# A change to a kernel

A Trainium2 kernel in raw Bass. Each change is traced through the code before it is run; then its result is given, and at the end why.

## The inputs

From the reference program:

~~~python
kernel_name = 'mk_xattn_seq_d4_seqx_r4_67b0c2'
~~~

The reference program's inputs, by name, type and shape:

~~~text
x: float32 [32, 128, 1024]
ctx_4096: float32 [32, 128, 1024]
mask_Bx1x4096_ff1: float32 [32, 1, 1024]
L0_xattn_W_in: float32 [384, 128]
L0_xattn_b_in: float32 [384]
L0_xattn_W_out: float32 [128, 128]
L0_xattn_b_out: float32 [128]
L1_xattn_W_in: float32 [384, 128]
L1_xattn_b_in: float32 [384]
L1_xattn_W_out: float32 [128, 128]
L1_xattn_b_out: float32 [128]
L2_xattn_W1: float32 [6, 6]
L2_xattn_g1: float32 [6]
L2_xattn_b1: float32 [6]
L2_xattn_W2: float32 [3, 6]
L2_xattn_g2: float32 [3]
L2_xattn_b2: float32 [3]
L2_xattn_W3: float32 [1, 3]
L2_xattn_g3: float32 [1]
L2_xattn_b3: float32 [1]
L3_xattn_W_in: float32 [384, 128]
L3_xattn_b_in: float32 [384]
L3_xattn_W_out: float32 [128, 128]
L3_xattn_b_out: float32 [128]
~~~

## The kernel

This version passes the check below. Parts that the changes do not touch are left out, as marked.

~~~python
import itertools
from contextlib import ExitStack
import numpy as np
import concourse.bass as bass
from concourse import mybir
F32 = mybir.dt.float32
BF16 = mybir.dt.bfloat16
U16 = mybir.dt.uint16
ALU = mybir.AluOpType
ACT = mybir.ActivationFunctionType
AX = mybir.AxisListType
N, C, T = 32, 128, 1024
H, DH, CHUNK = 8, 16, 64
NT = T // 128
K, KP = 30, 32
# ... lines 16 to 20 left out
LAYERS = 3
KEY_BUFS = 3
BPB = 8
BUFS = 2
TURNS = BPB // BUFS
BODY = N // BPB
# ... lines 27 to 29 left out
BODY_D = N // BPD
PAIRS = T // (2 * CHUNK)
BSTEPS = LAYERS * PAIRS
STEPS = BPB * BSTEPS
PASSES = BPB * LAYERS
TILES = BPB * NT
SPAN = STEPS // TILES
# ... lines 37 to 40 left out
SQUARE_AT, SPLIT_AT, MASK_AT = 5, 17, 20
# ... lines 42 to 47 left out
LOW_OUT_AT, LOW_IN_AT = 5, 6
HOT_AT, FETCH_AT, SELECT_AT = 8, 10, 12
# ... lines 50 to 54 left out
GROUPS = 32
NF = NT * GROUPS
HALF_G = GROUPS // 2 * 24
# ... lines 58 to 63 left out
def real(i, r, per):
    return not isinstance(i, int) or 0 <= i * per + r < BODY * per
def uses_of_step(i, s):
    uses = []
    u, w = s // BSTEPS, s // PAIRS
    if real(i, s, STEPS):
        for h in XX_AT.get(s % BSTEPS, ()):
            if real(i, u + 1, BPB):
                uses.append(("xx", u + 1, h))
        part = s % PAIRS - 2
        if part >= 0 and real(i, w + 1, PASSES):
            uses.append((PARTS[part][0], w + 1, PARTS[part][1]))
# ... lines 76 to 93 left out
def use_parity(i, use):
    name, rel, h = use
    at = (1 if not isinstance(i, int) else i) * (BPB if name == "xx" else PASSES) + rel
    return NUMBER[(name, at, h)] % 2
def use_count(i, use, each):
    name, rel, h = use
    per = BPB if name == "xx" else PASSES
    if isinstance(i, int):
# ... lines 102 to 106 left out
def at_least(i, count, before):
    return max(count, before) if isinstance(i, int) else count
def flat(ap):
    return ap.rearrange("p a b -> p (a b)")
START = 1
def start_counts(pool, counts):
    for count in counts:
        pool.sem_inc(count, START)
def attention_and_neighbours(nc, dram, keep):
    with ExitStack() as es:
# ... lines 117 to 121 left out
        def sem(name):
            counts.append(es.enter_context(nc.semaphore(name)))
            return counts[-1]
# ... lines 125 to 135 left out
        iota_p = sb("iota_p", [128, 1])
# ... lines 137 to 148 left out
        v_b = sb("v_b", [128, 2, 16, 128])
        k_bd = sb("k_bd", [128, KEY_BUFS, 4, 512])
# ... lines 151 to 164 left out
        low = sb("low", [128, NT, KP], BF16)
# ... lines 166 to 168 left out
        iota8 = sb("iota8", [128, 8], BF16)
        turns = sb("turns", [128, 2])
        oh_b = sb("oh_b", [128, NF, 8], BF16)
        pts = sb("pts", [128, BUFS, 3 * NT])
        table = sb("table", [128, BUFS, 3, 24], BF16)
        left = sb("left", [128, 2, 24])
        low_all = sb("low_all", [128, 2, GROUPS * 128], BF16)
        picked = sb("picked", [128, 2, GROUPS * 24])
        rel = sb("rel", [128, 3, NT, GROUPS])
        own = sb("own", [128, 3, NT, GROUPS])
        apart = sb("apart", [128, 3, NF])
        sqr = sb("sqr", [128, 3, NF])
        r2 = sb("r2", [128, 2, NF])
        centred = sb("centred", [128, STRIPS, GRAM + 1])
        r2m = centred[:, :, :].rearrange("p j x -> p (j x)")[:, 0:3 * NF].rearrange("p (c f) -> p c f", c=3)
        real_rows = sb("real_rows", [128, 1])
        typical, gram = keep["typical"], keep["gram"]
        sides = sb("sides", [128, 4, NF])
        good = sb("good", [128, 2, NF])
# ... lines 188 to 194 stand in the diff
        G = ps("G", [128, 512])
        SC = ps("SC", [128, 2, 512])
        PT = ps("PT", [128, 512])
        OP = ps("OP", [128, 3, 128])
        GR = OP[:, 2, :]
        consts_in = sem("consts_in")
        zeroed = sem("zeroed")
        ctx_in = [sem(f"ctx_in{u}") for u in range(BUFS)]
        x_in = [sem(f"x_in{u}") for u in range(BUFS)]
        mask_in = [sem(f"mask_in{u}") for u in range(BUFS)]
        by_chunk_in = [sem(f"by_chunk_in{u}") for u in range(BUFS)]
        pj_ready = sem("pj_ready")
        pj_free = [sem(f"pj_free{b}") for b in range(2)]
        squared = sem("squared")
        cols_out = sem("cols_out")
        cols_in = [sem(f"cols_in{u}") for u in range(BUFS)]
        pts_in = [sem(f"pts_in{u}") for u in range(BUFS)]
        pool_split = sem("pool_split")
        dist_row_ready = sem("dist_row_ready")
        mask_row_ready = sem("mask_row_ready")
        keys_in = [sem(f"keys_in{b}") for b in range(KEY_BUFS)]
        bias_ready = sem("bias_ready")
        scored = sem("scored")
# ... lines 218 to 223 left out
        pv_ready = sem("pv_ready")
        o_ready = sem("o_ready")
        y_masked = sem("y_masked")
        added = sem("added")
        stats_ready = sem("stats_ready")
        moments_ready = sem("moments_ready")
        pool_ln = sem("pool_ln")
        rstd_ready = sem("rstd_ready")
        applied = [sem(f"applied{j}") for j in range(2)]
        x2_out = [sem(f"x2_out{u}") for u in range(BUFS)]
        y3_out = sem("y3_out")
        pd_ready = sem("pd_ready")
        pd_copied = sem("pd_copied")
        topped = sem("topped")
        top_step = sem("top_step")
        nbr_out = sem("nbr_out")
        low_step = sem("low_step")
        low_ready = sem("low_ready")
        high_pair = sem("high_pair")
# ... lines 243 to 248 stand in the diff
        hot_ready = sem("hot_ready")
        fetched = sem("fetched")
        picked_ready = sem("picked_ready")
        select_step = sem("select_step")
        selected = sem("selected")
        apart_ready = sem("apart_ready")
        sqr_ready = sem("sqr_ready")
        r2_step = sem("r2_step")
        r2_ready = sem("r2_ready")
        good_ready = sem("good_ready")
        legs_ready = sem("legs_ready")
        sides_ready = sem("sides_ready")
        across_ready = sem("across_ready")
        sign_step = sem("sign_step")
        signs_ready = sem("signs_ready")
        base_ready = sem("base_ready")
        both_ready = sem("both_ready")
        cross_ready = sem("cross_ready")
        turn_ready = sem("turn_ready")
# ... lines 268 to 280 left out
        CONSTS = [(ident, dram["ident"]), (pick3, dram["pick3"]), (two_chunks, dram["two_chunks"]),
                  (neg3, dram["neg3"]), (half_neg, dram["half_neg"]), (pow_half, dram["pow_half"]), (iota_p, dram["iota_p"]), (iota8, dram["iota8"]), (turns, dram["turns"]), (real_rows, dram["real_rows"])]
# ... lines 283 to 286 left out
            eng.wait_ge(arrivals[u % BUFS], START + (i * TURNS + u // BUFS + 1) * 16)
        def all_steps(eng, step):
            for s in range(STEPS):
                step(0, s)
            with eng.Fori(1, BODY - 1) as i:
                for s in range(STEPS):
                    step(i, s)
            for s in range(STEPS):
                step(BODY - 1, s)
            for s in range(TAIL):
                step(BODY, s)
        def place(r):
            return (r // PAIRS) % LAYERS, r // BSTEPS
        def y_half(w):
            return w % 2
        def lagging(i, s, at):
            v, rest_of = divmod(s - BSTEPS - at, BSTEPS)
            return v if rest_of == 0 and real(i, v, BPB) else None
        def lagging_tile(i, s, at):
            v, rest_of = divmod(s - BSTEPS - at, BSTEPS)
# ... lines 307 to 312 stand in the diff
        @block.sync
        def _(sp):
            def mask_by_chunk(u, b):
                chunks = dram["mask"][b].rearrange("o (p two k) -> two o p k", two=2, k=CHUNK)
                for h in range(2):
                    sp.dma_start(by_chunk[32 * h:32 * h + 32, :].rearrange("r (p k) -> r p k", k=CHUNK),
                                 chunks[h].broadcast_to([32, PAIRS, CHUNK])).then_inc(by_chunk_in[u], 16)
            for u in range(BUFS):
                sp.wait_ge(zeroed, START)
                sp.dma_start(ctx[:, u, :], dram["ctx"][u]).then_inc(ctx_in[u], 16)
                if u == 0:
                    for tile, src in CONSTS:
                        sp.dma_start(tile[:, :], src).then_inc(consts_in, 16)
                    for j in range(LAYERS):
                        sp.dma_start(w_in[:, j, :], dram["w_in"][j]).then_inc(consts_in, 16)
                        sp.dma_start(w_out[:, j, :], dram["w_out"][j]).then_inc(consts_in, 16)
                        sp.dma_start(b_in[:, j, :], dram["b_in"][j]).then_inc(consts_in, 16)
                        sp.dma_start(b_out[:, j:j + 1], dram["b_out"][j]).then_inc(consts_in, 16)
                sp.dma_start(mask[:, u, :], dram["mask"][u].broadcast_to([128, T])).then_inc(mask_in[u], 16)
# ... lines 332 to 334 left out
            def columns_out(i, ub):
# ... lines 336 to 339 left out
                sp.wait_ge(table_ready, at_least(i, START + i * BPB + ub - 1, START))
# ... lines 341 to 345 left out
            def columns_in(i, ub):
                sp.wait_ge(cols_out, START + (i * BPB + ub + 1) * 16)
                alone(sp)
                sp.wait_ge(pd_copied, at_least(i, START + i * 2 * TILES + 2 * NT * (ub - 1), START))
                alone(sp)
                sp.dma_start(xcol[:, ub % BUFS, :], dram["half_norms"][i * BPB + ub, 0].rearrange("(t p) -> p t", p=128), allow_slow_non_contiguous=True).then_inc(cols_in[ub % BUFS], 16)
            def keys_of_heads(i, pair):
                w, part = pair // (PAIRS // 2), pair % (PAIRS // 2)
                copied(sp, i, ("k", w, part // 2))
                alone(sp)
                sp.wait_ge(scored, at_least(i, START + i * STEPS + 2 * (pair - KEY_BUFS + 1), START))
                alone(sp)
                for h in range(H):
                    own = slice(DH * h, DH * h + DH)
                    sp.dma_start(k_bd[own, pair % KEY_BUFS, :, h * CHUNK:(h + 1) * CHUNK],
                                 k_t[own, w % 2, part * 4 * CHUNK:(part + 1) * 4 * CHUNK].rearrange("p (c k) -> p c k", k=CHUNK)).then_inc(keys_in[pair % KEY_BUFS], 16)
            sp.wait_ge(zeroed, START + 3)
            for pair in range(KEY_BUFS - 1):
# ... lines 364 to 371 left out
            def step(i, s):
                if real(i, s, STEPS) and s % 2 == 0 and real(i, s // 2 + KEY_BUFS - 1, STEPS // 2):
                    keys_of_heads(i, s // 2 + KEY_BUFS - 1)
                ub = s // BSTEPS + 1
                if real(i, s, STEPS) and real(i, ub, BPB):
                    if s % BSTEPS == COLS_OUT_AT:
                        columns_out(i, ub)
                    if s % BSTEPS == COLS_IN_AT:
                        columns_in(i, ub)
                v = lagging(i, s, 0)
                if v is not None:
# ... lines 383 to 390 left out
                v = lagging(i, s, 1)
                if v is not None and more(i, v):
# ... lines 393 to 395 left out
                v = lagging(i, s, LOW_OUT_AT)
                if v is not None:
# ... lines 398 to 403 left out
                    rows = dram["low"][b].rearrange("t (g q k) -> q g t k", q=4, k=KP)
                    for q in range(4):
                        sp.dma_start(rows[q], low[32 * q:32 * q + 32, :, :]).then_inc(low_out, 16)
                v = lagging(i, s, 6)
                if v is not None:
# ... lines 409 to 414 left out
                    if more(i, v):
                        sp.dma_start(mask[:, v % BUFS, :], dram["mask"][b + BUFS].broadcast_to([128, T])).then_inc(mask_in[v % BUFS], 16)
# ... lines 417 to 419 left out
                v = lagging(i, s, OWN_AT)
                if v is not None:
# ... lines 422 to 424 left out
                    mine = dram["ctx"][b].rearrange("c (t q g) -> c q t g", q=4, g=GROUPS)
                    for c, row in enumerate((0, 2, 1)):
                        for q in range(4):
                            sp.dma_start(own[32 * q:32 * q + 32, c, :, :], mine[row, q:q + 1].broadcast_to([32, NT, GROUPS])).then_inc(own_in, 16)
                v = lagging(i, s, RHO_OUT_AT)
                if v is not None:
# ... lines 431 to 434 left out
                v = lagging(i, s, TYPICAL_AT)
                if v is not None:
# ... lines 437 to 441 left out
                    sp.dma_start(typical[:, :], dram["sph"][0][0, TYPICAL:TYPICAL + 1, 0:1].broadcast_to([128, 1])).then_inc(typical_in, 16)
                v = lagging(i, s, SPH_OUT_AT)
                if v is not None:
# ... lines 445 to 450 left out
            sp.wait_ge(sph_out, START + N * 32)
            sp.wait_ge(rho_out, START + N * 16)
            alone(sp)
            for u in range(BUFS):
                sp.wait_ge(x2_out[u], START + N // BUFS * 16)
            sp.wait_ge(y3_out, START + N * 16)
            sp.wait_ge(nbr_out, START + N * 16)
        @block.tensor
        def _(pe):
# ... lines 460 to 465 left out
                bank = claim(i, ("xx", ub, h))
                landed(pe, ctx_in, i, ub)
                pe.wait_ge(squared, START + i * BPB + ub + 1)
                pe.matmul(bank, half_neg[:, :], sq[:, h * HALF:(h + 1) * HALF], start=True, stop=True).then_inc(pj_ready, 1)
            def projection(i, name, pw, h):
                pu, pj = pw // LAYERS, pw % LAYERS
                landed(pe, ctx_in, i, pu)
                bank = claim(i, (name, pw, h))
                if name != "v":
                    n = "qk".index(name)
                    pe.matmul(bank, w_in[:, pj, n * C:(n + 1) * C], ctx[:, pu % BUFS, h * HALF:(h + 1) * HALF],
                              start=True, stop=True).then_inc(pj_ready, 1)
                    return
                w_v = w_in[:, pj, 2 * C:3 * C].rearrange("p (g e d) -> p e g d", g=4, e=2)
                for m in range(8):
                    t0 = (8 * h + m) * CHUNK
                    for e in range(2):
                        last = pe.matmul(bank[64 * e:64 * e + 64, m * 64:(m + 1) * 64], ctx[:, pu % BUFS, t0:t0 + CHUNK],
                                         w_v[:, e, :, :], start=True, stop=True)
# ... lines 485 to 490 stand in the diff
                pe.wait_ge(picked_ready, START + 2 * tile + e)
# ... lines 492 to 498 stand in the diff
                v = lagging(i, s, GRAM_AT)
                if v is not None:
                    pe.wait_ge(centre_ready, START + i * BPB + v + 1)
                    for j in range(STRIPS):
                        last = pe.matmul(GR[0:GRAM, 0:GRAM + 1], centred[:, j, 0:GRAM], centred[:, j, :], start=False, stop=True, skip_group_check=True)
                    last.then_inc(gram_ready, 1)
            def projected(i, r):
                h = (r % PAIRS) // 4
                bank = claim(i, ("y", r // PAIRS, h))
                pe.wait_ge(o_ready, START + i * STEPS + r + 1)
                pe.matmul(bank, w_out[:, (r // PAIRS) % LAYERS, :], o_t[:, (r // 4) % 2, :], start=True, stop=True).then_inc(pj_ready, 1)
            def step(i, s):
                u, w, p = s // BSTEPS, s // PAIRS, s % PAIRS
                if real(i, s, STEPS):
                    bank = SC[:, s % 2, :]
                    if p == 0:
                        pe.wait_ge(mask_row_ready, START + i * BPB + u + 1)
                        copied(pe, i, ("v", w, 0))
                        copied(pe, i, ("v", w, 1))
                    pe.wait_ge(exped, at_least(i, START + i * STEPS + s - 1, START))
                    pe.wait_ge(keys_in[s // 2 % KEY_BUFS], START + (i * (STEPS // 2 // KEY_BUFS) + s // 2 // KEY_BUFS + 1) * 128)
# ... lines 520 to 522 left out
                    for cols in (slice(0, 256), slice(256, 512)):
                        for ch in range(2):
                            here = slice(toks + ch * CHUNK, toks + (ch + 1) * CHUNK)
                            last = pe.matmul(bank[64 * ch:64 * ch + 64, cols], q_t[:, w % 2, here], k_bd[:, s // 2 % KEY_BUFS, s % 2 * 2 + ch, cols],
                                             start=False, stop=True, skip_group_check=True)
                    last.then_inc(scored, 1)
                for name, rel, h in uses_of_step(i, s):
                    if name == "xx":
                        squares(i, rel, h)
                    elif name != "y":
# ... lines 533 to 549 left out
                if real(i, r, STEPS):
# ... lines 551 to 553 left out
                    for ch in range(2):
                        for g in range(4):
                            last = pe.matmul(OP[32 * g:32 * g + 32, r % 2, ch * CHUNK:(ch + 1) * CHUNK],
                                             v_b[:, (r // PAIRS) % 2, 2 * (r % PAIRS) + ch, 32 * g:32 * g + 32],
                                             prob_t[:, r % 2, g * 128 + ch * CHUNK:g * 128 + (ch + 1) * CHUNK],
                                             start=True, stop=True)
                    last.then_inc(pv_ready, 1)
                elif lagging(i, s, GRAM_AT) is not None:
                    pe.wait_ge(o_ready, START + N * BSTEPS)
# ... lines 563 to 566 left out
                for e in range(2):
                    at = lagging_tile(i, s, FETCH_AT + e)
                    if at is not None:
                        fetch(i, at[0], at[1], e)
            pe.wait_ge(cleared, START + 1)
            pe.matmul(GR[0:GRAM, 0:GRAM + 1], v_b[:, 0, 0, 0:GRAM], v_b[:, 0, 0, 0:GRAM + 1], start=True, stop=True)
# ... lines 573 to 579 left out
        def _(act):
# ... lines 581 to 597 left out
                act.activation(vrow[:, h * HALF:(h + 1) * HALF], bank, ACT.Identity).then_inc(free, 1)
            def projection(i, name, pw, h):
                done = at_least(i, START + i * STEPS + PAIRS * (pw - 1), START)
                if name != "v":
                    act.wait_ge(scored, done)
                    bank, free = produced(i, (name, pw, h))
                    here = slice(h * HALF, (h + 1) * HALF)
                    if name == "q":
                        act.activation(q_t[:, pw % 2, here], bank, ACT.Identity, bias=b_in[:, pw % LAYERS, 0:1]).then_inc(free, 1)
                    else:
                        act.activation(k_t[:, pw % 2, here], bank, ACT.Identity, scale=DH ** -0.5, bias=k_bias[:, pw % LAYERS:pw % LAYERS + 1]).then_inc(free, 1)
                    return
                act.wait_ge(pv_ready, done)
                bank, free = produced(i, (name, pw, h))
                for e in range(2):
                    src = bank[64 * e:64 * e + 64, :].rearrange("p (m d) -> p m d", d=DH)
                    dst = v_b[64 * e:64 * e + 64, pw % 2, 8 * h:8 * h + 8, :].rearrange("p m (g e d) -> p (m g) e d", g=4, e=2)[:, :, e, :]
                    last = act.activation(dst, src, ACT.Identity)
                last.then_inc(free, 1)
# ... lines 617 to 625 stand in the diff
                    square(i, u + 1, False)
                for name, rel, h in uses_of_step(i, s):
                    if name == "xx":
                        squares(i, rel, h)
                    elif name != "y":
                        projection(i, name, rel, h)
                r = s - LAG_Y
                if real(i, r, STEPS) and r % 4 == 3:
                    jj, uu = place(r)
                    h = (r % PAIRS) // 4
                    bank, free = produced(i, ("y", r // PAIRS, h))
                    if h == 0:
                        if jj == 0:
                            act.wait_ge(applied[1], START + i * BPB + uu)
                        elif jj == 1:
                            act.wait_ge(y3_out, START + (i * BPB + uu) * 16)
                        else:
                            act.wait_ge(applied[0], START + i * BPB + uu + 1)
                    act.activation(y_b[:, y_half(r // PAIRS), h * HALF:(h + 1) * HALF], bank, ACT.Identity, bias=b_out[:, jj:jj + 1]).then_inc(free, 1)
                if real(i, s, STEPS) and s % SPAN < 2:
                    tt, h = s // SPAN, s % SPAN
                    act.wait_ge(pd_ready, START + i * 2 * TILES + 2 * tt + h + 1)
                    act.wait_ge(topped, at_least(i, START + i * TILES + tt - DIST_BUFS + 1, START))
# ... lines 649 to 652 left out
                if real(i, s, STEPS):
                    act.wait_ge(maxed, START + i * STEPS + s + 1)
                    act.wait_ge(transposed, at_least(i, START + i * STEPS + s - 3, START))
                    act.wait_ge(recip_ready, at_least(i, START + i * STEPS + s - 1, START))
# ... lines 657 to 661 left out
                if real(i, r, STEPS):
                    act.wait_ge(transposed, START + i * STEPS + r + 1)
                    act.wait_ge(pv_ready, at_least(i, START + i * STEPS + r - 1, START))
                    act.activation(prob_t[:, r % 2, :], PT[:, :], ACT.Identity).then_inc(pt_ready, 1)
                r = s - LAG_PV
                if real(i, r, STEPS):
                    act.wait_ge(pv_ready, START + i * STEPS + r + 1)
                    if r % 4 == 0 and real(i, r - 8, STEPS):
                        act.wait_ge(pj_ready, START + use_count(i, ("y", (r - 8) // PAIRS, ((r - 8) % PAIRS) // 4), 1))
                    act.activation(o_t[:, (r // 4) % 2, (r % 4) * 128:(r % 4 + 1) * 128], OP[:, r % 2, :], ACT.Identity,
                                   bias=b_in[:, (r // PAIRS) % LAYERS, 2:3]).then_inc(o_ready, 1)
                r = s - LAG_LN
                if real(i, r, STEPS) and r % PAIRS == PAIRS - 1 and place(r)[0] < 2:
                    jj, uu = place(r)
                    act.wait_ge(rstd_ready, START + i * 2 * BPB + 2 * uu + jj + 1)
                    act.activation(xb[:, uu % BUFS, :], y_b[:, y_half(r // PAIRS), :], ACT.Identity, scale=rstd[:, jj, 1:2], bias=rstd[:, jj, 2:3]).then_inc(applied[jj], 1)
                for e in range(2):
                    at = lagging_tile(i, s, FETCH_AT + e)
                    if at is not None:
                        tile = (i * BPB + at[0]) * NT + at[1]
                        act.wait_ge(fetched, START + 2 * tile + e + 1)
                        act.wait_ge(selected, at_least(i, START + tile - 1, START))
# ... lines 684 to 694 stand in the diff
                    act.activation(sqr[:, :, :], apart[:, :, :], ACT.Square).then_inc(sqr_ready, 1)
                v = lagging(i, s, ROOT_AT)
                if v is not None:
                    b = i * BPB + v
                    act.wait_ge(r2_ready, START + b + 1)
                    act.wait_ge(rho_out, START + b * 16)
                    act.wait_ge(centre_ready, START + b)
                    act.activation(sides[:, 0:3, :], r2m, ACT.Sqrt).then_inc(sides_ready, 1)
                v = lagging(i, s, ACROSS_AT)
                if v is not None:
                    b = i * BPB + v
                    act.wait_ge(legs_ready, START + b + 1)
                    act.activation(sides[:, 3, :], across, ACT.Abs).then_inc(across_ready, 1)
                    act.activation(signs[:, 0, :], across, ACT.Sign, scale=SIGN_SCALE, bias=turns[:, 0:1]).then_inc(sign_step, 1)
                    act.activation(signs[:, 1, :], legs[:, 1, :], ACT.Sign, scale=SIGN_SCALE, bias=turns[:, 0:1])
                    act.wait_ge(sign_step, START + b + 1)
                    act.activation(left_half, signs[:, 0, :], ACT.Identity, scale=-float(np.pi / 4), bias=turns[:, 1:2]).then_inc(signs_ready, 1)
                v = lagging(i, s, ANGLE_AT)
                if v is not None:
                    act.wait_ge(ratio_ready, START + i * BPB + v + 1)
                    act.wait_ge(sph_out, START + (i * BPB + v) * 32)
                    act.activation(angle[:, :, :], ratio[:, :, :], ACT.Arctan).then_inc(angle_ready, 1)
# ... lines 717 to 723 left out
            act.wait_ge(gram_ready, START + N)
# ... lines 725 to 727 left out
        def _(pool):
            start_counts(pool, counts)
            pool.memset(centred[:, :, :], 0.0).then_inc(cleared, 1)
            pool.memset(v_b[:, 0, :, :], 0.0).then_inc(zeroed, 1)
            pool.memset(v_b[:, 1, :, :], 0.0).then_inc(zeroed, 1)
            pool.memset(k_bd[:, :, :, :], 0.0).then_inc(zeroed, 1)
            pool.wait_ge(consts_in, START + 16 * NCONST)
            def split_row(i, ub, part, prior):
                row = dist_row[:, ub % BUFS, :]
                if prior is None:
# ... lines 738 to 741 left out
                if part == 0:
# ... lines 743 to 748 left out
                if part == 1:
                    last = pool.tensor_tensor(rest[0:96, :], vrow[0:96, :], row[0:96, :], ALU.subtract)
                if part == 2:
                    last = pool.tensor_copy(row[32:64, :], rest[32:64, :])
                if part == 3:
                    last = pool.tensor_copy(row[64:96, :], rest[64:96, :])
                if part == 4:
                    last = pool.tensor_tensor(rest[64:96, :], rest[64:96, :], row[64:96, :], ALU.subtract)
                if part == SPLITS:
# ... lines 758 to 761 left out
                pool.wait_ge(pool_split, START + (i * BPB + ub) * SPLITS + part + 1)
            def step(i, s):
                u = s // BSTEPS
# ... lines 765 to 769 left out
                v = lagging(i, s, BASE_AT)
                if v is not None:
# ... lines 772 to 774 left out
                    pool.tensor_tensor(base[:, :, :], sides[:, 1:3, :], sides[:, 2:4, :], ALU.add).then_inc(base_ready, 1)
                    pool.wait_ge(base_ready, START + b + 1)
                    pool.tensor_tensor(both, base[:, 0, :], base[:, 1, :], ALU.mult).then_inc(both_ready, 1)
                v = lagging(i, s, CROSS_AT)
                if v is not None:
                    b = i * BPB + v
                    for c in range(2):
                        last = pool.tensor_tensor(ratio[:, c, :], legs[:, c, :], base[:, 1 - c, :], ALU.mult)
                    last.then_inc(cross_ready, 1)
                    pool.wait_ge(cross_ready, START + b + 1)
                part = s % BSTEPS - SPLIT_AT
                if real(i, s, STEPS) and 0 <= part <= SPLITS and real(i, u + 1, BPB):
                    split_row(i, u + 1, part, START + i * STEPS + r + 1)
# ... lines 788 to 816 left out
                v = lagging(i, s, TABLE_AT)
                if v is not None:
                    make_table(i, v)
                at = lagging_tile(i, s, SELECT_AT)
                if at is not None:
                    select(i, at[0], at[1])
                features(i, s)
            def make_table(i, v):
# ... lines 825 to 832 left out
                pool.wait_ge(fetched, at_least(i, START + (b - 1) * 2 * NT, START))
                pool.wait_ge(pts_in[v % BUFS], START + (i * TURNS + v // BUFS + 1) * 48)
                alone(pool)
                src, dst = pts[:, v % BUFS, :], table[:, v % BUFS, :, :]
# ... lines 837 to 841 left out
            def select(i, v, t):
# ... lines 843 to 850 left out
                mine = oh_b[:, t * GROUPS:(t + 1) * GROUPS, :].unsqueeze(3).to_broadcast([128, GROUPS, 8, 3])
# ... lines 852 to 858 left out
            def features(i, s):
                v = lagging(i, s, APART_AT)
                if v is not None:
# ... lines 862 to 864 left out
                    pool.tensor_tensor(apart[:, :, :], rel[:, :, :, :].rearrange("p c t g -> p c (t g)"),
                                       own[:, :, :, :].rearrange("p c t g -> p c (t g)"), ALU.subtract).then_inc(apart_ready, 1)
                v = lagging(i, s, R2_AT)
                if v is not None:
                    b = i * BPB + v
                    pool.wait_ge(sqr_ready, START + b + 1)
                    pool.tensor_tensor(r2[:, 1, :], sqr[:, 0, :], sqr[:, 2, :], ALU.add).then_inc(r2_step, 1)
                    pool.wait_ge(r2_step, START + b * R2_LINKS + 1)
                    pool.tensor_tensor(r2[:, 0, :], r2[:, 1, :], sqr[:, 1, :], ALU.add).then_inc(r2_step, 1)
# ... lines 874 to 880 left out
                    pool.tensor_tensor(r2m[:, 1, :], r2m[:, 2, :], sqr[:, 1, :], ALU.add).then_inc(r2_ready, 1)
                v = lagging(i, s, LEGS_AT)
                if v is not None:
# ... lines 884 to 887 left out
                    pool.tensor_tensor(across, apart[:, 0, :], good[:, 1, :], ALU.mult)
                    pool.tensor_tensor(legs[:, :, :], apart[:, 1:3, :], good[:, :, :], ALU.mult).then_inc(legs_ready, 1)
                v = lagging(i, s, TURN_AT)
                if v is not None:
# ... lines 892 to 894 left out
                v = lagging(i, s, RATIO_AT)
                if v is not None:
# ... lines 897 to 899 left out
                    pool.tensor_tensor(ratio[:, :, :], ratio[:, :, :], both.unsqueeze(1).to_broadcast([128, 2, NF]), ALU.mult).then_inc(ratio_ready, 1)
                v = lagging(i, s, SPH_AT)
                if v is not None:
# ... lines 903 to 908 left out
                v = lagging(i, s, CENTRE_AT)
                if v is not None:
# ... lines 911 to 922 left out
            for part in range(SPLITS + 1):
                split_row(0, 0, part, None)
            all_steps(pool, step)
        @block.vector
        def _(dve):
            dve.wait_ge(consts_in, START + 16 * NCONST)
            def mask_rows(i, ub):
                dve.wait_ge(by_chunk_in[ub % BUFS], START + (i * TURNS + ub // BUFS + 1) * 32)
                dve.wait_ge(scored, at_least(i, START + i * STEPS + BSTEPS * (ub - 1), START))
                dve.tensor_scalar(mask_row[:, ub % BUFS, :], by_chunk[:, :], 0.0, neg3[:, 0:1], ALU.is_le, ALU.mult).then_inc(mask_row_ready, 1)
            def neighbours(i, r):
                new, part = r // SPAN, r % SPAN
                begun, ended = real(i, r, STEPS), real(i, r - SPAN, STEPS)
                def counted_before(part, at):
                    first = i * TILES + new
                    ops = [op for group in TOP_PARTS[:part] + (" ".join(TOP_PARTS[part].split()[:at]),) for op in group.split()]
                    ops = sum(op[0] in "MR" and begun or op[0] in "mr" and ended for op in ops)
                    return ops if isinstance(i, int) and first == 0 else first * LINKS - 3 + ops
# ... lines 941 to 945 left out
                for at, op in enumerate(TOP_PARTS[part].split()):
# ... lines 947 to 963 left out
                    elif op[0] in "Rr":
                        dve.match_replace(row, best, row, NEG_BIG).then_inc(top_step, 1)
                    else:
                        if t == 0 and k == 0:
                            dve.wait_ge(nbr_out, at_least(i, START + (i * BPB + uu - 1) * 16, START))
# ... lines 969 to 972 left out
            def step(i, s):
                u = s // BSTEPS
                if real(i, s, STEPS):
                    dve.wait_ge(scored, START + i * STEPS + s + 1)
                    dve.tensor_reduce(row_max[:, s % 2, :], SC[:, s % 2, :].rearrange("p (h k) -> p h k", h=8), AX.X, ALU.max,
                                      negate=True).then_inc(maxed, 1)
                if real(i, s, STEPS) and s % BSTEPS == MASK_AT and real(i, u + 1, BPB):
                    mask_rows(i, u + 1)
                r = s - LAG_SUM
                if real(i, r, STEPS):
                    dve.wait_ge(exped, START + i * STEPS + r + 1)
                    dve.wait_ge(normed, at_least(i, START + i * STEPS + r - 1, START))
# ... lines 985 to 991 left out
                    dve.bn_stats(stats[:, 1, :], y_b[:, y_half(r // PAIRS), HALF:T]).then_inc(stats_ready, 1)
                    dve.wait_ge(stats_ready, START + norm + 1)
                    alone(dve)
                    dve.bn_aggr(moments[:, jj, :], stats[:, :, :]).then_inc(moments_ready, 1)
                r = s - LAG_TOP
                if real(i, r, STEPS) or real(i, r - SPAN, STEPS):
                    neighbours(i, r)
                v = lagging(i, s, LOW_AT)
                if v is not None:
                    indices(i, v)
                v = lagging(i, s, HIGH_AT)
                if v is not None:
                    b = i * BPB + v
                    dve.wait_ge(high_pair, START + b + 1)
                    dve.wait_ge(selected, START + b * NT)
                    wide = [128, NF, 4, 2]
                    dve.tensor_tensor(oh_b[:, :, :].rearrange("p n (m two) -> p n m two", two=2), high[:, :, :].unsqueeze(2).to_broadcast(wide),
                                      iota8[:, :].rearrange("p (m two) -> p m two", two=2).unsqueeze(1).to_broadcast(wide), ALU.is_equal).then_inc(high_ready, 1)
                at = lagging_tile(i, s, HOT_AT)
# ... lines 1011 to 1019 stand in the diff
                    dve.wait_ge(both_ready, START + b + 1)
                    dve.reciprocal(both, both).then_inc(inverse_ready, 1)
            def indices(i, v):
                b = i * BPB + v
                n = 0
                def link(ins):
                    nonlocal n
                    n += 1
                    ins.then_inc(low_step, 1)
                    dve.wait_ge(low_step, START + b * 2 + n)
                    alone(dve)
                dve.wait_ge(topped, START + (b + 1) * NT)
                alone(dve)
                here = nbr[:, v % BUFS, :, :].rearrange("p t k -> p (t k)")
                dve.tensor_scalar(low_u[:, :], here, 127, None, ALU.bitwise_and)
                link(dve.transpose(nbr_t[:, :], here))
                dve.wait_ge(low_out, START + b * 64)
                dve.tensor_copy(low[:, :, :].rearrange("p t k -> p (t k)"), low_u[:, :]).then_inc(low_ready, 1)
                link(dve.tensor_scalar(high_u[:, :], nbr_t[:, :], 7, None, ALU.logical_shift_right))
                dve.tensor_copy(high[:, :, :], high_u[:, :].unsqueeze(2).to_broadcast([128, NF, 2])).then_inc(high_pair, 1)
# ... lines 1040 to 1043 left out
ROWS, PIECES = 3 * N, 2 * K
LOADS = (0, 4, 12, 20, K)
PARTS_S = 4
SHARE = N * NT // PARTS_S
BN_ROW = (("W1", 36), ("W2", 18), ("W3", 3), ("g1", 6), ("g2", 3), ("g3", 1), ("b1", 6), ("b2", 3), ("b3", 1))
BN_TABLES = (N, ROWS, 3, 128)
# ... lines 1050 to 1052 left out
POINTS = N * T * K
def batch_norms(nc, dram, keep):
    att, gram, typical = keep["att"], keep["gram"], keep["typical"]
    with ExitStack() as es:
# ... lines 1057 to 1060 left out
        def sem(name):
            return es.enter_context(nc.semaphore(name))
        S = sb("sph_rows", [128, 4, K, NF])
        row = sb("bn_row", [128, sum(width for _, width in BN_ROW)])
# ... lines 1065 to 1082 left out
        L1 = sb("L1", [ROWS, 2, 3, N])
        L2 = sb("L2", [ROWS, 2, 3, N])
        L3 = sb("L3", [ROWS, 4, 4, N])
# ... lines 1086 to 1088 left out
        pairs = sb("pairs", [ROWS, 3, N])
# ... lines 1090 to 1106 left out
        top = sb("top", [128, N * NT])
        total = sb("total", [128, N * NT])
# ... lines 1109 to 1135 left out
        at = dict(zip([name for name, _ in BN_ROW], itertools.accumulate([width for _, width in BN_ROW], initial=0)))
        given = {name: row[:, at[name]:at[name] + width] for name, width in BN_ROW}
# ... lines 1138 to 1151 left out
        PAIRS_K = K // 2
        @block.sync
        def _(sp):
            sp.dma_start(row[:, :], dram["bn_row"].broadcast_to([128, row.shape[1]])).then_inc(par_in, 16)
            sp.dma_start(tables[:, :], dram["bn_tables"]).then_inc(par_in, 16)
            for x, (k0, k1) in enumerate(zip(LOADS, LOADS[1:])):
                for c in range(3):
                    src = dram["sph"][c].rearrange("n (q k) f -> n q k f", q=4)[:, :, k0:k1, :]
                    sp.dma_start(S[N * c:N * (c + 1), :, k0:k1, :], src).then_inc(sph_in[x], 16)
            sp.wait_ge(par_in, 16 * 2)
        @block.tensor
        def _(pe):
# ... lines 1164 to 1204 left out
        def _(pool):
# ... lines 1206 to 1213 left out
        def _(act):
# ... lines 1215 to 1248 left out
        def _(dve):
# ... lines 1250 to 1261 left out
            def own_block(dst, spread, src):
                wide = list(spread.shape)
                mine = chan
                for _ in range(len(wide) - 2):
# ... lines 1266 to 1275 left out
            wide = [ROWS, 6, N]
            dve.tensor_tensor(L1[:, :, :, :].rearrange("p h j b -> p (h j) b"), delta.unsqueeze(1).to_broadcast(wide),
                              v1c[:, :].unsqueeze(2).to_broadcast(wide), ALU.mult)
            wide = [ROWS, 3, N]
# ... lines 1280 to 1286 left out
            link(dve.tensor_tensor(pairs[:, :, :], gram[0:ROWS, 0:ROWS].rearrange("p (c f) -> p c f", c=3),
                                   delta.unsqueeze(1).to_broadcast([ROWS, 3, N]), ALU.mult))
# ... lines 1289 to 1306 left out
            def norm(which, st, rows, width, g, b):
                done, count = {2: (z2_seen, PIECES), 3: (z3_seen, PAIRS_K)}[which]
                dve.wait_ge(done, count)
# ... lines 1310 to 1313 left out
                at = (slice(0, rows), slice(0, width))
                link(dve.tensor_copy(mean[at], SUM[0:rows, 0:width]))
                link(dve.tensor_tensor(off[at], mv[0:rows, 0:width, 0], mean[at], ALU.subtract))
                link(dve.tensor_tensor(off[at], off[at], off[at], ALU.mult))
                mark(dve.tensor_tensor(off[at], off[at], mv[0:rows, 0:width, 1], ALU.add))
                wait(dve, f"var_sum{which}")
                mark(dve.tensor_copy(var[at], SUM[0:rows, 2:2 + width]))
                scale_and_shift(which, at, g, b)
            def scale_and_shift(which, at, g, b):
                wait(dve, f"inv{which}")
                link(dve.tensor_tensor(gain[which - 1][at], inv[at], g, ALU.mult))
                link(dve.tensor_tensor(shift[which - 1][at], mean[at], gain[which - 1][at], ALU.mult))
                mark(dve.tensor_tensor(shift[which - 1][at], b, shift[which - 1][at], ALU.subtract))
# ... lines 1327 to 1362 left out
QG = NT // 2 * GROUPS
def neighbour_sum(nc, dram, keep):
    with ExitStack() as es:
# ... lines 1366 to 1370 left out
        def sem(name):
            counts.append(es.enter_context(nc.semaphore(name)))
            return counts[-1]
# ... lines 1374 to 1380 left out
        lo2 = sb("lo2", [128, BUFD, NT, GROUPS, 2], BF16)
# ... lines 1382 to 1387 left out
        oh_a = sb("d_oh_a", [128, 2, GROUPS, 128], BF16)
# ... lines 1389 to 1442 left out
        def is_first(i, u):
            return isinstance(i, int) and i == 0 and u == 0
        def is_last(i, u):
            return isinstance(i, int) and i == BODY_D - 1 and u == BPD - 1
        @block.sync
        def _(sp):
# ... lines 1449 to 1466 left out
            def body(i, u):
                b = counter(i, u)
                if not (isinstance(i, int) and i * BPD + u + BUFD >= N):
# ... lines 1470 to 1473 left out
                if not is_first(i, u):
                    before, slot = counter(i, u - 1), (u - 1) % BUFD
                    if not is_last(i, u):
# ... lines 1477 to 1484 left out
                if not is_last(i, u):
# ... lines 1486 to 1492 left out
            sp.wait_ge(normed, START + N)
            sp.dma_start(dram["out"][N - 1], y[:, (BPD - 1) % BUFD, :]).then_inc(out_done[(BPD - 1) % BUFD], 16)
            for u in range(BUFD):
                sp.wait_ge(out_done[u], START + N // BUFD * 16)
        @block.tensor
        def _(pe):
            pe.wait_ge(consts_in, START + 16 * len(CONSTS))
            def weighted_sum(b, u, hh, part):
                if part == 0:
# ... lines 1502 to 1504 left out
                for m in range(4 * part, 4 * part + 4):
                    last = pe.matmul(AG[:, hh, :], x2_t[:, u % BUFD, m, :], dense[hh][:, m, :], start=(m == 0), stop=(m == 7))
                if part == 1:
                    last.then_inc(summed, 1)
            def body(i, u):
# ... lines 1510 to 1515 left out
                for t in range(NT):
# ... lines 1517 to 1519 left out
                    for e in range(2):
# ... lines 1521 to 1523 left out
                        for g in range(16 * e, 16 * e + 16):
                            col = (t % 4) * GROUPS + g
                            for part in range(3):
                                last = pe.matmul(DM[:, x % DM_BANKS, (g % 16) * 32:(g % 16 + 1) * 32].rearrange("p (q m) -> p q m", q=4),
                                                 oh_a[:, t % 2, g, :], placed[:, t // 4, :, part, col, :], start=(part == 0), stop=(part == 2))
# ... lines 1529 to 1536 left out
            for part in range(2):
                weighted_sum(last_batch, BPD - 1, 1, part)
        @block.scalar
        def _(act):
# ... lines 1541 to 1547 left out
            def body(i, u):
# ... lines 1549 to 1553 left out
                for x in range(2 * NT):
# ... lines 1555 to 1561 left out
                    if x == 1 and not is_last(i, u):
# ... lines 1563 to 1569 left out
        def _(pool):
# ... lines 1571 to 1602 left out
            def body(i, u):
# ... lines 1604 to 1608 left out
                if not is_last(i, u):
# ... lines 1610 to 1618 left out
        def _(dve):
# ... lines 1620 to 1640 left out
            def spread(b, i, u, t):
                if t >= 2 or not is_first(i, u):
                    dve.wait_ge(dense_ready, START + b(2 * NT, 2 * (t - 1)))
                wide = [128, GROUPS, 64, 2]
                dve.tensor_tensor(oh_a[:, t % 2, :, :].rearrange("p g (a two) -> p g a two", two=2),
                                  lo2[:, u % BUFD, t, :, :].unsqueeze(2).to_broadcast(wide),
                                  iota[:, :].rearrange("p (a two) -> p a two", two=2).unsqueeze(1).to_broadcast(wide), ALU.is_equal).then_inc(oh_ready, 1)
            def one_hot_blocks(b):
                wide = [128, 2 * QG, 4, 2]
                dve.tensor_tensor(oh_m[:, :, :, :].rearrange("p h c (m two) -> p (h c) m two", two=2),
                                  hi2[:, :, :, :].rearrange("p h c two -> p (h c) two").unsqueeze(2).to_broadcast(wide),
                                  iota_m[:, :].rearrange("p (m two) -> p m two", two=2).unsqueeze(1).to_broadcast(wide), ALU.is_equal).then_inc(oh_m_ready, 1)
            def compact_blocks(b, i, u, h):
# ... lines 1654 to 1658 left out
                for part in range(3):
                    last = dve.tensor_tensor(compact[:, h, part, :, :].rearrange("p c (m two) -> p c m two", two=2),
                                             oh_m[:, h, :, :].rearrange("p c (m two) -> p c m two", two=2),
                                             at3[:, part, h, :, :].unsqueeze(2).to_broadcast(wide), ALU.mult)
# ... lines 1663 to 1681 left out
            def body(i, u):
                b = counter(i, u)
                for t in range(NT):
# ... lines 1685 to 1687 left out
                    if t == 2 and not is_last(i, u):
                        indices(counter(i, u + 1), i, u + 1)
                    if t == 3 and not is_last(i, u):
# ... lines 1691 to 1693 left out
                    if t == 5 and not is_last(i, u):
                        one_hot_blocks(counter(i, u + 1))
                    if t >= 6 and not is_last(i, u):
# ... lines 1697 to 1707 left out
def build(nc, dram):
    with ExitStack() as es:
# ... lines 1710 to 1713 left out
        keep["att"] = es.enter_context(nc.sbuf_tensor("att_all", [128, N * NT, KP], F32))
# ... lines 1715 to 1720 left out
def constants():
# ... lines 1722 to 1730 left out
    for _ in range(3):
# ... lines 1732 to 1741 left out
    out["iota_p"] = np.arange(128, dtype=np.float32).reshape(128, 1)
    tables = np.zeros((128, sum(BN_TABLES)), np.float32)
    rows = np.eye(3, dtype=np.float32)
    tables[0:ROWS] = np.concatenate([np.tile(np.eye(N, dtype=np.float32), (3, 1)), np.kron(rows, np.full((N, N), 1.0 / N, np.float32)),
                                     np.repeat(rows, N, axis=0), np.full((ROWS, 128), 1.0 / 128, np.float32)], axis=1)
# ... lines 1747 to 1752 left out
def kernel(**inputs):
# ... lines 1754 to 1756 left out
    arrays, dram = {}, {}
    def given(name, a):
        a = np.ascontiguousarray(a)
        arrays[f"in_{name}"] = a
        return nc.dram_tensor(f"in_{name}", a.shape, mybir.dt.from_np(a.dtype), kind="ExternalInput").ap()
# ... lines 1762 to 1768 left out
    dram["bn_row"] = given("bn_row", np.concatenate([np.asarray(inputs[f"L2_xattn_{name}"]).reshape(1, -1) for name, _ in BN_ROW], axis=1))
    for name, a in constants().items():
        dram[name] = given(name, a)
        if a.dtype == np.uint16:
            dram[name] = dram[name].bitcast(BF16)
    dram["half_norms"] = nc.dram_tensor("half_norms", (N, 1, T), F32, kind="Internal").ap()
    dram["nbr"] = nc.dram_tensor("nbr_scratch", (N, 128, NT * KP), U16, kind="Internal").ap()
    dram["low"] = nc.dram_tensor("low_scratch", (N, NT, GROUPS * 128), BF16, kind="Internal").ap()
    dram["sph"] = [nc.dram_tensor(f"sph_scratch{c}", (N, 128, NF), F32, kind="Internal").ap() for c in range(3)]
    dram["x2"] = nc.dram_tensor("x2_scratch", (N, C, T), F32, kind="Internal").ap()
    dram["y3"] = nc.dram_tensor("y3_scratch", (N, C, T), F32, kind="Internal").ap()
    dram["out"] = nc.dram_tensor("out", (N, C, T), F32, kind="ExternalOutput").ap()
# ... lines 1781 to 1783 left out
~~~

## The check

Each version is built for the chip and then run in the instruction-level simulator with its race detector on. The run must end, and the outputs must be finite and agree with the reference within bounds. A version can fail by a data race, a semaphore race, a deadlock, NaN or inf, wrong values, a read of memory that it has not written, or a refusal by the build. The simulator fills memory that was never written with NaN and refuses most reads of bytes that still belong to an earlier tile. The race detector takes semaphore waits and drains, with what follows from them, as order. Queue order serves between TensorE's matmuls and transposes, except in the row-tile case below; on another engine it does not order a compute instruction's write after an earlier compute instruction's read, whatever the distance. It also counts as data races, when nothing orders them, two engines on one PSUM bank and 32-partition quadrant, reads included; two matmuls from different row tiles of one tiling mode into one bank and quadrant; and two Pool instructions in which different Q7 cores both read or both write the same 16 partitions, the cores being counted from each operand's start partition. A wait on an engine's compute instruction covers its earlier compute instructions. Most reads of SBUF or PSUM bytes last written under another tensor's name are refused, padding included.

## Change 1, to the kernel above

~~~diff
--- before.py
+++ after.py
@@ -188,7 +188,7 @@
         legs = sb("legs", [128, 2, NF])
         signs = sb("signs", [128, 2, NF])
         angle = sb("angle", [128, 2, NF])
-        hot, ratio, base, both = low_all, apart[:, 0:2, :], sqr[:, 0:2, :], sqr[:, 2, :]
+        ratio, base, both = apart[:, 0:2, :], sqr[:, 0:2, :], sqr[:, 2, :]
         across, turn, left_half = r2[:, 0, :], r2[:, 1, :], good[:, 0, :]
         PJ = ps("PJ", [128, 2, 512])
         PD = ps("PD", [128, 512])
@@ -243,6 +243,7 @@
         high_ready = sem("high_ready")
         low_out = sem("low_out")
         low_in = [sem(f"low_in{b}") for b in range(2)]
+        spare_in = [sem(f"spare_in{t}") for t in range(2, NT - 1)]
         own_in = sem("own_in")
         table_step = sem("table_step")
         table_ready = sem("table_ready")
@@ -307,6 +308,18 @@
             if rest_of % SPAN or not real(i, v, BPB):
                 return None
             return v, rest_of // SPAN
+        def is_last(i, v):
+            return isinstance(i, int) and i * BPB + v == N - 1
+        def low_home(i, v, t):
+            if not is_last(i, v) or t < 2:
+                return low_all[:, t % 2, :], low_in[t % 2], ((i * BPB + v) * (NT // 2) + t // 2 + 1) * 16
+            if t == NT - 1:
+                return low_all[:, 0, :], low_in[0], ((N - 1) * (NT // 2) + 2) * 16
+            if t < 2 + KEY_BUFS:
+                room = k_bd[:, t - 2, :, :].rearrange("p c k -> p (c k)")
+            else:
+                room = v_b[:, t - 2 - KEY_BUFS, :, :].rearrange("p m d -> p (m d)")
+            return room.bitcast(BF16), spare_in[t - 2], 16
         def alone(eng):
             eng.sem_inc(passed, 1)
         block = es.enter_context(nc.Block())
@@ -485,6 +498,7 @@
                 last.then_inc(pj_ready, 1)
             def fetch(i, v, t, e):
                 tile = (i * BPB + v) * NT + t
+                ones = low_home(i, v, t)[0]
                 pe.wait_ge(hot_ready, START + tile + 1)
                 if t == 0 and e == 0:
                     pe.wait_ge(table_ready, START + i * BPB + v + 1)
@@ -492,7 +506,7 @@
                 for g in range(GROUPS // 2):
                     col = (e * (GROUPS // 2) + g) * 128
                     for part in range(3):
-                        last = pe.matmul(G[:, g * 24:(g + 1) * 24], hot[:, t % 2, col:col + 128], table[:, v % BUFS, part, :],
+                        last = pe.matmul(G[:, g * 24:(g + 1) * 24], ones[:, col:col + 128], table[:, v % BUFS, part, :],
                                          start=(part == 0), stop=(part == 2))
                 last.then_inc(fetched, 1)
             def products_of_features(i, s):
@@ -617,9 +631,16 @@
             def load_low(i, v, t):
                 tile = (i * BPB + v) * NT + t
                 act.wait_ge(low_out, START + (i * BPB + v + 1) * 64)
-                act.wait_ge(fetched, at_least(i, START + 2 * (tile - 1), START))
+                if not is_last(i, v) or t < 2:
+                    act.wait_ge(fetched, at_least(i, START + 2 * (tile - 1), START))
+                if is_last(i, v) and t == NT - 1:
+                    act.wait_ge(fetched, START + 2 * ((N - 1) * NT + 1))
+                if is_last(i, v) and 2 <= t < NT - 1:
+                    act.wait_ge(scored, START + N * BSTEPS)
+                    act.wait_ge(pv_ready, START + N * BSTEPS)
                 alone(act)
-                act.dma_start(low_all[:, t % 2, :], dram["low"][i * BPB + v][t:t + 1].broadcast_to([128, GROUPS * 128])).then_inc(low_in[t % 2], 16)
+                home, landing, _ = low_home(i, v, t)
+                act.dma_start(home, dram["low"][i * BPB + v][t:t + 1].broadcast_to([128, GROUPS * 128])).then_inc(landing, 16)
             def step(i, s):
                 u = s // BSTEPS
                 if real(i, s, STEPS) and s % BSTEPS == SQUARE_AT and real(i, u + 1, BPB):
@@ -684,11 +705,17 @@
                         act.activation(picked[:, at[1] % 2, e * HALF_G:(e + 1) * HALF_G], G[:, 0:HALF_G], ACT.Identity).then_inc(picked_ready, 1)
                 for t in range(2):
                     v = lagging(i, s, LOW_IN_AT + 2 * t)
-                    if v is not None:
+                    if v is not None and not is_last(i, v):
+                        load_low(i, v, t)
+                v = lagging(i, s, LOW_IN_AT)
+                if v is not None and is_last(i, v):
+                    for t in range(NT - 1):
                         load_low(i, v, t)
                 at = lagging_tile(i, s, SELECT_AT)
-                if at is not None and at[1] + 2 < NT:
+                if at is not None and not is_last(i, at[0]) and at[1] + 2 < NT:
                     load_low(i, at[0], at[1] + 2)
+                if at is not None and is_last(i, at[0]) and at[1] == 0:
+                    load_low(i, at[0], NT - 1)
                 v = lagging(i, s, SQUARE_REL_AT)
                 if v is not None:
                     act.wait_ge(apart_ready, START + i * BPB + v + 1)
@@ -1011,9 +1038,10 @@
                 if at is not None:
                     v, t = at
                     b = i * BPB + v
-                    dve.wait_ge(low_in[t % 2], START + (b * (NT // 2) + t // 2 + 1) * 16)
+                    home, landing, count = low_home(i, v, t)
+                    dve.wait_ge(landing, START + count)
                     alone(dve)
-                    dve.tensor_scalar(hot[:, t % 2, :], low_all[:, t % 2, :], iota_p[:, 0:1], None, ALU.is_equal).then_inc(hot_ready, 1)
+                    dve.tensor_scalar(home, home, iota_p[:, 0:1], None, ALU.is_equal).then_inc(hot_ready, 1)
                 v = lagging(i, s, INVERSE_AT)
                 if v is not None:
                     b = i * BPB + v
~~~

### Trace

1. The diff, hunk by hunk.
 - Hunk 1 drops the alias `hot` (it was `low_all`).
 - Hunk 2 adds `spare_in`, five semaphores for t = 2..6.
 - Hunk 3 adds `is_last` and `low_home`, which map a tile to a buffer view, a semaphore and a count. Buffers are `low_all` [128, 2, 4096] BF16, `k_bd` slots 0..2 and `v_b` halves 0..1.
 - Hunks 4 and 5 make the PE `fetch` read `ones` from `low_home`.
 - Hunk 6 changes the ACT `load_low` waits (`fetched`, `scored`, `pv_ready`) and the DMA destination and semaphore.
 - Hunk 7 moves when ACT calls `load_low` for the last batch: tiles 0..6 together at `LOW_IN_AT`, tile 7 at the select of tile 0.
 - Hunk 8 makes the DVE one-hot wait on `landing` and write `home` in place.

2. Constants. PAIRS = 1024/128 = 8, BSTEPS = 24, STEPS = 192, TILES = 64, SPAN = 3, BODY = 4, NT = 8. `LOW_IN_AT` = 6, `HOT_AT` = 8, `FETCH_AT` = 10, `SELECT_AT` = 12. The last batch is 31.

3. Does `is_last` ever see batch 31 with an integer `i`? For i = 3, `lagging` at 6 gives v = (s-30)//24, and s ≤ 191 gives v ≤ 6, batch 30. In the tail, `step(BODY, s)` has i = 4; s = 6 gives divmod(-24, 24) = (-1, 0), and `real(4, -1, 8)` holds since 31 < 32. So batch 31 is i = 4, v = -1, and 4*8-1 = 31 = N-1. The loop variable of `Fori` covers only i = 1, 2, whose batches never reach 31. Closed.

4. Sizes of the spare rooms. A `k_bd` slot is 4*512 = 2048 fp32 = 8192 bytes; a `v_b` half is 16*128 = 2048 fp32 = 8192 bytes. As BF16 each has 4096 elements = GROUPS*128. t = 2, 3, 4 take `k_bd` slots 0, 1, 2; t = 5, 6 take `v_b` halves 0, 1. All indices are in range, and the tensor names stay the same for the write and the reads. Closed.

5. Low-slot counts. For t = 0 and 1 of batch 31 the count is (31*4+1)*16 on each semaphore. Tile 7 goes to slot 0 on `low_in[0]` with (31*4+2)*16, one DMA after tile 0. That agrees with batch 31 posting two DMAs to `low_in[0]` and one to `low_in[1]`. Each `spare_in` gets one DMA, count 16 over START. Closed.

6. Are the reused rooms idle before tiles 2..6 land? `scored` ≥ START + 768 means every score matmul has read `k_bd`; `pv_ready` ≥ START + 768 means every weighted sum has read `v_b`. N*BSTEPS = 768 = 4*192. Writers of those rooms after the opening memsets (the key DMAs and the ACT copies into `v_b`) feed those matmuls through `keys_in` and `copied`. The order holds if the waits can be met at that point. LAG_PV is left out, so whether `pv_ready` is complete by ACT's tail step 6 is not visible. This stays open, but the wait is not the first one ACT meets.

7. Now ACT's program order in tail step s = 6. The new loop is `for t in range(NT - 1): load_low(i, v, t)`, so t = 0 comes first, then t = 1 in the same step. In the old code t = 1 was called at `LOW_IN_AT + 2 * t` = 8, that is s = 8. Is the wait of t = 1 still satisfiable at s = 6?

8. t = 0: tile = 31*8 = 248. `act.wait_ge(fetched, at_least(i, START + 2 * (tile - 1), START))` needs START + 494, both halves of tiles 0..246. Tile 246 is batch 30, t = 6. Its second half is due where divmod(s-24-11, 24) = (-2, 18), so s = 5. ACT has by then copied its halves in steps 4 and 5. This wait is met.

9. t = 1: tile = 249, and the branch `if not is_last(i, v) or t < 2:` applies since t < 2. The wait needs START + 496, so both halves of tile 247 (batch 30, t = 7) must be fetched. Half e = 0 of tile 247: divmod(s-34, 24) = (-2, 21) at s = 7. Half e = 1: divmod(s-35, 24) = (-2, 21) at s = 8. PE is a separate instruction stream and may run ahead of ACT, so the question is whether PE can complete both halves while ACT stands at s = 6.

10. In `fetch`, `pe.wait_ge(picked_ready, START + 2 * tile + e)`. For tile 247, e = 0 it needs START + 494, which is ACT's copies through tile 246, done by ACT's step 5. So PE can fetch the first half, and `fetched` reaches START + 495. For e = 1 it needs START + 495, the copy of tile 247, e = 0. The single accumulator `G[:, g * 24:(g + 1) * 24]` is reused by both halves, which is why that wait exists.

11. Who raises `picked_ready` to START + 495? `act.activation(picked[:, at[1] % 2, e * HALF_G:(e + 1) * HALF_G], G[:, 0:HALF_G], ...).then_inc(picked_ready, 1)`, under `at = lagging_tile(i, s, FETCH_AT + e)`. For tile 247, e = 0 ACT reaches it at s = 7. ACT at s = 6 finds divmod(-28, 24) = (-2, 20), with 20 % 3 = 2, and no copy is made in step 6. So ACT waits in step 6 for a fetch that waits for ACT's step 7. ACT executes its stream in order, with its own program counter, as the Trainium skill's overview states of the engines, and nothing else increments `picked_ready` past START in the printed lines.

12. Could the old code have met this wait? At s = 8 the e-loop precedes the load in `step`; ACT had copied tile 247 e = 0 at s = 7 and waited `fetched` 2*247+2 = 496 for e = 1 at s = 8, before the load. So the old position was just late enough, and the new one is two steps too early.

13. Remaining places, briefly. Tile 7 is loaded at the select of tile 0, s = 12 of batch 31, and waits START + 2*249: both halves of tile 248, copied by ACT at steps 10 and 11. That is met in principle. The DVE in-place compare reads and writes the same BF16 elements in SBUF with identical access patterns, with an fp32 `iota_p` scalar as before. PE reads after `hot_ready`. These close, but tile 7's load is not reached.

14. Weighing. The cycle of steps 9 to 11 rests on printed constants and waits and holds on every schedule: ACT needs `fetched` 496, PE needs `picked_ready` 495, ACT's copy stands behind its own wait. The `pv_ready` wait in step 6 is only possible trouble and lies later in ACT's stream. No data race precedes it in the changed lines, as the first 31 batches follow the old paths. The forecast is a hang in the tail.

Verdict before the run: it deadlocks (chance of passing: 3 in 100).

### Result

The version deadlocked.

~~~text
DeadlockException: Deadlock detected!
simulate(): machine quiescent with 45 timeline(s) still parked — deadlock:
  core 0 I-45650: parked on SemWait { wait: SyncWait { sync_type: semaphore, id: 168, ant_name: Some("picked_ready"), wait_mode: sem_ge_imm, wait_value: Some(496), wait_reg: None }, receive_overhead_ns: 29 }
  core 0 I
~~~

## Trying a fix

Steps 9 to 11 found it: `picked_ready` 496 is START + 2*247 + 1, the wait of PE for half e = 1 of tile 247. The message is cut there. Tile 1's load must return to `LOW_IN_AT + 2`, with the spare loads behind it.

~~~diff
--- before.py
+++ after.py
@@ -706,9 +706,9 @@
                 for t in range(2):
                     v = lagging(i, s, LOW_IN_AT + 2 * t)
-                    if v is not None and not is_last(i, v):
+                    if v is not None:
                         load_low(i, v, t)
-                v = lagging(i, s, LOW_IN_AT)
+                v = lagging(i, s, LOW_IN_AT + 2)
                 if v is not None and is_last(i, v):
-                    for t in range(NT - 1):
+                    for t in range(2, NT - 1):
                         load_low(i, v, t)
                 at = lagging_tile(i, s, SELECT_AT)
~~~

At tail step 8 ACT has already made the copy of step 7 and has itself waited for `fetched` START + 496, so tile 1's load passes. Tiles 2 to 6 still load early, one each on `spare_in`. The remaining risk is their wait for `pv_ready` START + 768: the lags are left out, but two more steps only help it. Unprinted readers of `k_bd` or `v_b` could still race; the printed ones are covered by `scored` and `pv_ready`. Chance of passing: 85 in 100.

The patched version passed the check.

The run confirms that the waits of tiles 1 to 6 can be met at tail step 8, and that the reused rooms pass the race check; the patched version was not run on a chip. The patch cures the fault. It gives up part of the hoist: tile 1 returns to its old place, and the loads of tiles 2 to 6 start two steps later than the change had them.

## Why change 1 failed

The rule that decides the case comes from the code: a wait may not stand ahead, on one engine, of the instruction that its release depends on. The Trainium skill's overview gives each engine its own instruction stream, and its page on debugging hangs lists unsatisfiable semaphore waits as a cause, so a chip would hang too (not run).

Before the change, `LOW_IN_AT + 2 * t` put tile 1's load behind both copies.

The trace in hindsight. The forecast was right, by the right cause. Steps 9 to 11 decided it, and step 12 is right that the wait could be met at the old position. Its "just late enough" is not shown, and neither is the "must" in the text before the patch: by the printed waits, tile 1's load has to stand behind ACT's copy of tile 247's half e = 0 in tail step 7. A place between that copy and the old position was not tried, and left-out lines of PE's step 8 could bear on it. Step 6 left a doubt that rested on the left-out LAG_PV. The patched version keeps the `scored` and `pv_ready` waits, now in tail step 8, and ends, so they can be met there; it does not show whether step 6 was late enough. The in-place compare and the casts of `k_bd` and `v_b`, which steps 4 and 13 accepted, pass there too.

To carry over. When a load is hoisted earlier in an engine's stream, check that each wait it carries can be met without an instruction that the same engine issues later, following the chain through the other engines.
